# A change to a kernel

A Trainium2 kernel in raw Bass. Each change is traced through the code before it is run; then its result is given, and at the end why.

## The inputs

From the reference program:

~~~python
kernel_name = 'mk_flamingo_gated_d1_seqx_r4_f0c29f'
~~~

The reference program's inputs, by name, type and shape:

~~~text
x: float32 [64, 128, 512]
ctx_2048: float32 [64, 128, 512]
g_xattn: float32 [1]
g_ffn: float32 [1]
L0_xattn_Wh: float32 [4, 128, 128]
L0_xattn_wg_w: float32 [512, 512]
L0_xattn_wo_w: float32 [512, 512]
L0_xattn_gn_gamma: float32 [512]
L0_xattn_gn_beta: float32 [512]
L0_ffn_gate_w: float32 [1408, 512]
L0_ffn_up_w: float32 [1408, 512]
L0_ffn_down_w: float32 [512, 1408]
L0_ffn_gate_s: float32 [1408]
L0_ffn_up_s: float32 [1408]
L0_ffn_down_s: float32 [512]
~~~

## The kernel

This version passes the check below. Parts that the changes do not touch are left out, as marked.

~~~python
import numpy as np
import concourse.bass as bass
from concourse import mybir
from contextlib import ExitStack
B, S, D, H, HD, NI = 64, 128, 512, 4, 128, 11
# ... lines 6 to 12 stand in the diff
    + [f"xl{i}" for i in range(4)]
    + [f"{name}{i}" for name in ("ct", "vst", "wst", "wl", "xa", "x1s", "res", "out") for i in range(2)]
    + ["wys", "wyl", "x2s", "x2l"]
    + ["scr0", "scr1", "wld0", "wld1"]
    + ["ones", "eps", "rs", "rs2", "cthi", "ctlo", "sadd", "p15"]
    + ["wq0", "wq1", "wq2", "sst", "gst"]
    + ["p1", "p2", "p3", "p4", "p5", "p6", "p7", "p1c", "p5c", "sa", "sb", "oph", "hsh"]
    + ["sand", "opt", "opl", "oplp", "hsl", "u2", "c12", "c21", "c22", "ha", "hb"]
    + ["G", "tbx", "tbw", "tb2", "z", "v", "w", "lows", "o", "wo", "gm", "um", "dn"]
    + ["tbxh", "tbwh", "tb2h", "Ghi", "whhi", "cthf", "zhi", "wghi", "vev", "wev", "vhi", "wohi", "tg", "si", "hhi"]
    + ["st", "mv", "xn", "tbxe", "tbwe", "tb2e", "Glo", "whlo", "ctlf", "zlo", "wglo", "acc", "and", "low", "lowm"]
    + ["ad", "ahi", "alo", "flag", "vlo", "wolo", "nm", "nr", "aff", "wm", "wylo", "wyb", "x2b", "x1", "st2", "mv2", "nm2", "xn2", "ds", "h", "hlo"]
    + ["oe", "of"])
class Program:
    def __init__(self, engine, s):
        self.engine, self.s, self.seen = engine, s, {}
    def wait_ge(self, name, value):
        if self.seen.get(name, 0) < value:
            self.seen[name] = value
# ... lines 32 to 39 stand in the diff
def parts_with(m, i, unit):
    n = [k for k, (tile, first, end) in enumerate(PARTS) if tile == i and first <= unit < end][0]
    return len(PARTS) * m + n + 1
def slot_free(p, n):
    g, j = divmod(n, 15)
    if j < 11:
        p.wait_ge("h", 11 * g + j + 1)
    else:
        p.wait_ge("oe", 4 * g + j - 11 + 1)
def gated_layer(nc, x, ctx_t, wh, wh_t, wg, wo, gate_t, up_t, down_t, cols, rows, decay, eye, out):
    f32, f32r, u32, i32 = mybir.dt.float32, mybir.dt.float32r, mybir.dt.uint32, mybir.dt.int32
    ALU = mybir.AluOpType
    ACT = mybir.ActivationFunctionType
    AX = mybir.AxisListType
    stack = ExitStack()
    with stack:
        def sb(name, shape, dt=f32):
            return stack.enter_context(nc.sbuf_tensor(name, shape, dt))
        def f(ap):
            return ap.bitcast(f32)
        at = {}
        def placed(name, shape, dt=f32):
            at[name] = -(-nc.sbuf_base // 32) * 32
            return sb(name, shape, dt)
        def over(name, base, kib, shape, dt=f32):
            return nc.alloc_sbuf_tensor_at(name, shape, dt, offset=at[base] + int(1024 * kib))
        gate = placed("gate", [128, 4, INTER], f32r)
        up = placed("up", [128, 4, INTER], f32r)
        xreg = sb("xreg", [128, NI * 512], f32r)
        wgs = [xreg[:, 2048 * i:2048 * i + 2048].rearrange("p (k n) -> p k n", k=4) for i in range(2)]
        gs_ = [xreg[:, 4096 + 512 * i:4608 + 512 * i].rearrange("p (h n) -> p h n", h=4) for i in range(2)]
        g4 = [xreg[:, 4096 + 512 * i:4608 + 512 * i] for i in range(2)]
        misc = placed("misc", [128, 1216])
        acc = misc[:, 0:512].rearrange("p (h n) -> p h n", h=4)
        stg = misc[:, 512:1216]
        tbuf = misc[:, 0:1024].rearrange("p (t n) -> p t n", t=2)
        wyt = [placed(f"wyt{i}", [128, 4, 256], f32r) for i in range(2)]
        turned = [placed(f"turned{i}", [128, 4, 256]) for i in range(2)]
        wh_first = [turned[0][:, 2 * i:2 * i + 2, :].rearrange("p k (h n) -> p (k h) n", h=2) for i in range(2)]
        down = xreg[:, 0:NI * 512].rearrange("p (i n) -> p i n", i=NI)
        a_sb = [placed(f"a{i}", [128, 512], f32r) for i in range(2)]
        xbuf = placed("xbuf", [128, 2, 512])
        a_parts = [a[:, :].rearrange("p (h n) -> p h n", h=4) for a in a_sb]
        reg = placed("reg", [128, 84 * 256], f32r)
        def part(kib, n, **dims):
            v = reg[:, 256 * kib:256 * kib + n * int(np.prod(list(dims.values())))]
            names = list(dims)
            return v.rearrange(f"p ({' '.join(names)} n) -> p {' '.join(names)} n", **dims)
        xnt = [[part(16 * b + 8 * i, 512, k=4) for i in range(2)] for b in range(2)]
        whs = part(32, 128, q=2, h=4)
        zt = part(36, 512, q=2, h=4)
        ct = [[part(52 + 16 * b + 8 * i, 512, h=4) for i in range(2)] for b in range(2)]
        def wh_and_z(q, h, b):
            at = 8192 + 512 * q + 128 * h
            apart = 1024 + 1536 * q + 384 * h + 128 * b
            return reg[:, at:at + 2 * apart].rearrange("p (a n) -> p a n", a=2)[:, :, 0:128]
        hid = [part(22 * i, 512, i=NI) for i in range(2)]
        vs_later = [part(52 + 4 * i, 512, b=2) for i in range(2)]
        x2t = [part(68 + 8 * i, 512, k=4) for i in range(2)]
        wos = [[reg[:, 256 * kib:256 * kib + 512] for kib in (60, 62, 64, 66)],
               [reg[:, 256 * kib:256 * kib + 512] for kib in (44, 46, 48, 50)]]
        vs_first = [part(36 + 4 * i, 512, b=2) for i in range(2)]
        wyt_first = [part(32 + 2 * i, 128, k=4) for i in range(2)]
        xr = placed("xr", [128, 8, 512])
        xn = placed("xn", [128, 2, 512])
        tmp = sb("tmp", [128, 4, 512])
        raw = placed("raw", [128, 4, 512])
        colsb = sb("colsb", [128, 2 * NI + 10])
        ds = sb("ds", [128, 512])
        nbuf = placed("nbuf", [128, 2, 512])
        ident = sb("ident", [128, 128])
        tg = sb("tg", [128, 2])
        st = sb("st", [128, 4, 6])
        mv = sb("mv", [128, 8, 2])
        rs = sb("rs", [128, 8])
        st2 = sb("st2", [128, 4, 6])
        mv2 = sb("mv2", [128, 8, 2])
        rs2 = sb("rs2", [128, 8])
        lowm = sb("lowm", [128, 1])
        ones = sb("ones", [128, 1])
# ... lines 120 to 163 left out
        G1, G2, U2, S1, S2, S3, S4 = range(7)
# ... lines 165 to 173 left out
        def down_bank(t):
            if t < 4 * NS:
# ... lines 176 to 191 left out
        def py(t):
            if t in (1, 3):
                return banks[0]
            return ptb[:, :, :].rearrange("p k n -> p (k n)") if t % 2 else pyb[:, :]
        def vs_of(p):
            return vs_first if p in (1, 3) else vs_later
        def wyt_of(t):
            if t in (1, 3):
                return wyt_first
            return [w[:, :, 128 * (t % 2):128 * (t % 2) + 128] for w in wyt]
        def wt_of(q):
            return xbuf[:, :, :].rearrange("p t (k n) -> p (t k) n", n=256) if q == 1 else raw[:, 2:4, :].rearrange("p t (k n) -> p (t k) n", n=256)
        def tile_of(pair, t):
            return pair[:, :, 128 * (t % 2):128 * (t % 2) + 128]
        def wo_from(k):
            return xr[:, 4 + k, :] if k < 3 else stg[:, 0:512]
        def x2_pair(q, i):
            return x2t[i][:, :, 256 * (q % 2):256 * (q % 2) + 256]
        s = {name: stack.enter_context(nc.semaphore(f"s_{name}")) for name in SEMAPHORES}
        block = stack.enter_context(nc.Block())
        @block.sync
        def _(e):
            p = Program(e, s)
            def x_load(q):
                if q >= 4:
                    p.wait_ge("xn", 2 * q - 6)
                e.dma_start(xr[:, 2 * q % 8:2 * q % 8 + 2, :], x_v[:, 2 * q:2 * q + 2, :]).then_inc(s[f"xl{q % 4}"], 16)
            def ct_load(g, hp):
                if g == 1:
                    p.wait_ge(*(("ctlf", 2) if hp == 0 else ("ctlo", ctl(0, 3))))
                elif g:
                    p.wait_ge("ctlo", ctl(g - 1, 2 * hp + 1))
                e.dma_start(raw[:, 2 * hp:2 * hp + 2, :],
                            ct_v[:, 2 * hp:2 * hp + 2, 512 * g:512 * g + 512]).then_inc(s[f"ct{hp}"], 16)
            def weights_chunk(g):
                if g >= 8:
                    p.wait_ge(f"scr{g % 2}", 16 * (g // 2))
                src, dst, _ = chunks[g]
                e.dma_start(dst, src).then_inc(s[f"scr{g % 2}"], 16)
            def v_store(t):
                p.wait_ge("vev", t + 1)
                e.dma_start(v_s[:, t, :], tmp[:, 2 + t % 2, :]).then_inc(s[f"vst{t % 2}"], 16)
            def w_store(t):
                p.wait_ge("wev", t + 1)
                e.dma_start(w_s[t // 4, :, t % 4, :], tmp[:, t % 2, :]).then_inc(s[f"wst{t % 2}"], 16)
            def low_load(c, half):
                n = 2 * c + half
                p.wait_ge("and", n)
                at = 1408 * (c - 8) + 704 * half
                e.dma_start(stg[:, :], down_flat[:, at:at + 704]).then_inc(s["lowld"], 16)
            def v_load(q):
                if q:
                    p.wait_ge("vlo", q)
                else:
                    p.wait_ge("ctlo", ctl(NG - 1, 1))
                p.wait_ge("vst0", 16 * (q + 1))
                p.wait_ge("vst1", 16 * (q + 1))
                e.dma_start(raw[:, 0:2, :], v_s[:, 2 * q:2 * q + 2, :]).then_inc(s["vld"], 16)
            def w_load(q):
                if q == 0:
                    p.wait_ge("ctlo", ctl(NG - 1, 3))
                elif q == 1:
                    p.wait_ge("sst", 64)
                    p.wait_ge("sand", 16)
                elif q == 2:
                    p.wait_ge("tbwe", 2)
                else:
                    p.wait_ge("wylo", q - 2)
                p.wait_ge("wst0", 32 * (q // 2 + 1))
                p.wait_ge("wst1", 32 * (q // 2 + 1))
                e.dma_start(wt_of(q), w_s[q // 2, :, :, 256 * (q % 2):256 * (q % 2) + 256]).then_inc(s[f"wl{q % 2}"], 16)
            def down_load(i):
                if i == 0:
                    p.wait_ge("scr0", 96)
                    p.wait_ge("scr1", 96)
                    p.wait_ge("w", B)
                    p.wait_ge("v", B)
                    p.wait_ge("ad", 1)
                rows = slice(384 * i, min(384 * i + 384, INTER))
                e.dma_start(f(down[:, 3 * i:min(3 * i + 3, NI), :]), down_s[rows, :].rearrange("(i p) n -> p i n", p=128)).then_inc(s["dld"], 16)
            def x_again(q):
                if q >= 2:
                    p.wait_ge(f"x1s{q % 2}", 16 * (q // 2))
                else:
                    p.wait_ge("xn", 2 * q + 58)
                    if q:
                        p.wait_ge("ad", 1)
                e.dma_start(xr[:, 2 * (q % 2):2 * (q % 2) + 2, :], x_v[:, 2 * q:2 * q + 2, :]).then_inc(s[f"xa{q % 2}"], 16)
            def x1_store(q):
                p.wait_ge("x1", 2 * q + 2)
                e.dma_start(x1_s[:, 2 * q:2 * q + 2, :], xr[:, 2 * (q % 2):2 * (q % 2) + 2, :]).then_inc(s[f"x1s{q % 2}"], 16)
            def residual(q):
                p.wait_ge(f"x1s{q % 2}", 16 * (q // 2 + 1))
                if q >= 2:
                    p.wait_ge(f"out{q % 2}", 16 * (q // 2))
                else:
                    p.wait_ge("wolo", 4)
                    p.wait_ge("alo", 1)
                e.dma_start(xr[:, 4 + 2 * (q % 2):6 + 2 * (q % 2), :], x1_s[:, 2 * q:2 * q + 2, :]).then_inc(s[f"res{q % 2}"], 16)
            def out_store(q):
                p.wait_ge("of", 2 * q + 2)
                e.dma_start(out_v[:, 2 * q:2 * q + 2, :], xr[:, 4 + 2 * (q % 2):6 + 2 * (q % 2), :]).then_inc(s[f"out{q % 2}"], 16)
            def y_out(q):
                p.wait_ge("wyb", 2 * q - 2)
                if q > 2:
                    p.wait_ge("wyl", 64 * (q - 2))
                e.dma_start(wy_s.rearrange("t p n -> p t n"), tbuf).then_inc(s["wys"], 16)
            def x2_out(q):
                p.wait_ge("x2b", 2 * q - 2)
                e.dma_start(x2_s[q].rearrange("t p n -> p t n"), xbuf[:, :, :]).then_inc(s["x2s"], 16)
            def sums_store(u):
                k, half = divmod(u, 2)
                j0, j1 = ((0, 6), (6, 11))[half]
                p.wait_ge("sadd", 4 * u + 4)
                e.dma_start(ws_s[j0:j1, :, k, S1:S4 + 1, :].rearrange("j p o n -> p j (o n)"),
                            sums[u % 2][:, 0:j1 - j0, :, :].rearrange("p j o n -> p j (o n)")).then_inc(s["sst"], 16)
            def weights_copy(o, k):
                src, row = {G1: (gate_s, 0), G2: (gate_s, 256), U2: (up_s, 256)}[o]
                e.dma_start(ws_s[:, :, k, o, :].rearrange("j p n -> p j n"),
                            src[row + 128 * k:row + 128 * k + 128, :].rearrange("p (j n) -> p j n", n=128)).then_inc(s["gst"], 16)
            def weights_in(n):
                if n < 3:
                    p.wait_ge("sst", 64)
                    p.wait_ge("gst", 96)
                if n == 0:
                    p.wait_ge("o", B // 2)
                if n == 1:
                    p.wait_ge("wylo", B // 2 - 2)
                    p.wait_ge("vlo", B // 2)
                if n == 2:
                    p.wait_ge("x1s0", 16 * (B // 4))
                    p.wait_ge("x1s1", 16 * (B // 4))
                if n >= 3:
                    p.wait_ge("p4", n - 2)
                e.dma_start(f(wbuf[n % 3][:, :, :, :]), ws_s[n % NI]).then_inc(s[f"wq{n % 3}"], 16)
            def pair_in(q):
                p.wait_ge("x2s", 16 * (q - 1))
                if q < 2 * NS + 4:
                    p.wait_ge("wo", B)
                else:
                    p.wait_ge("opl", 5 * ((q - 2 * NS) // 4))
                to = fb if q % 4 < 2 else fa
                blocks_in(x2_s[q], to[:, q % 2, :, :], "x2l")
            def blocks_in(scratch, dst, name):
                src = scratch.rearrange("t (u r) (c a j) -> a r c (t u) j", u=4, c=4, a=4)
                for a in range(4):
                    to = dst[32 * a:32 * a + 32, :, :].rearrange("r c (x j) -> r c x j", j=32)
                    e.dma_start(to, src[a]).then_inc(s[name], 16)
            def y_in(q):
                p.wait_ge("wys", 16 * (q - 1))
                p.wait_ge(*(("wm", q + 2) if q > 2 else ("wm", 4)))
                blocks_in(wy_s, turned[0], "wyl")
            def x2_in(q):
                p.wait_ge("x2s", 16 * (q - 1))
                if q > 2:
                    p.wait_ge("tb2e", q + 2)
                blocks_in(x2_s[q], turned[1], "x2l")
            e.dma_start(xr[:, 0, :], x_v[:, 0, :]).then_inc(s["xf"], 16)
            e.dma_start(xr[:, 1, :], x_v[:, 1, :]).then_inc(s["xl0"], 16)
            e.dma_start(ident[:, :], eye).then_inc(s["eye"], 16)
            e.dma_start(xr[:, 2, :], x_v[:, 2, :]).then_inc(s["xs"], 16)
            e.dma_start(xr[:, 3, :], x_v[:, 3, :]).then_inc(s["xl1"], 16)
            e.dma_start(wh_first[0], wh_t.rearrange("h e d -> e h d")).then_inc(s["whr"], 16)
            e.dma_start(tmp[:, :, :], wg.rearrange("(k p) n -> p k n", p=128)).then_inc(s["wgr"], 16)
            ct_load(0, 1)
            e.dma_start(wh_first[1], wh.rearrange("h d e -> d h e")).then_inc(s["whr2"], 16)
# ... lines 358 to 360 left out
            ct_load(1, 0)
            ct_load(1, 1)
            w_store(0)
            w_store(1)
            x_load(4)
            v_store(0)
            v_store(1)
            weights_chunk(0)
            v_store(2)
            w_store(2)
            v_store(3)
            x_load(5)
            ct_load(2, 0)
            e.dma_start(colsb[:, :], cols).then_inc(s["cols"], 16)
            e.dma_start(ds[:, :], rows).then_inc(s["rows"], 16)
            for g in range(1, NG):
                more = g + 1 < NG
                if g < 12:
                    weights_chunk(g)
                if g <= 8:
                    p.wait_ge(f"scr{(g - 1) % 2}", 16 * ((g - 1) // 2 + 1))
                    p.wait_ge(f"wld{(g - 1) % 2}", 16 * ((g - 1) // 2))
                    _, src, dst = chunks[g - 1]
                    e.dma_start(f(dst), src).then_inc(s[f"wld{(g - 1) % 2}"], 16)
                if more:
                    w_store(4 * g - 1)
                else:
                    v_store(4 * g)
                    v_store(4 * g + 1)
                    w_store(LATE - 1)
                    p.wait_ge("xn", 63)
                    e.dma_start(xr[:, 4:7, :], wo_v[:, 0:3, :]).then_inc(s["wor"], 16)
                    v_store(4 * g + 2)
                    w_load(0)
                    v_load(1)
                    v_store(4 * g + 3)
                    w_load(1)
                    x_again(0)
                    break
                v_store(4 * g)
                ct_load(g + 1, 1)
                if g + 2 < NG:
                    x_load(2 * g + 4)
                v_store(4 * g + 1)
                if g < NG - 2:
                    w_store(4 * g)
                if 10 <= g < 14:
                    low_load(g - 2, 1)
                v_store(4 * g + 2)
                w_store(4 * g + (1 if g < NG - 2 else 0))
                v_store(4 * g + 3)
                if g + 2 < NG:
                    ct_load(g + 2, 0)
                    x_load(2 * g + 5)
                    w_store(4 * g + 2)
                else:
                    v_load(0)
                if g in (7, 9, 12, 14):
                    sums_store((7, 9, 12, 14).index(g))
                if 9 <= g < 13:
                    low_load(g - 1, 0)
                if g == NG - 2:
                    p.wait_ge("xn", 60)
                    e.dma_start(xr[:, 3, :], decay).then_inc(s["dec"], 16)
                    p.wait_ge("and", 24)
                    e.dma_start(stg[:, 0:512], wo_v[:, 3, :]).then_inc(s["wor3"], 16)
            w_store(LATE)
            x_again(1)
            v_load(2)
            w_store(LATE + 1)
            w_store(LATE + 2)
            v_load(3)
            w_store(LATE + 3)
            w_store(LATE + 4)
            w_store(LATE + 5)
            v_load(4)
            for g in range(NS):
                for step in range(15):
                    if step == 0 and g:
                        out_store(2 * g - 1)
# ... lines 441 to 462 stand in the diff
                    if g == 0 and 2 <= step < 6:
                        down_load(step - 2)
                    if g + 1 < NS and step == (9 if g else 10):
                        x2_in(2 * g + 2)
                    if g + 1 < NS and step == (12 if g else 13):
                        x2_in(2 * g + 3)
                    if g == NS - 1:
                        if step == 5:
                            for q in range(4):
                                pair_in(2 * NS + q)
                        if step in (8, 9, 10):
                            weights_in(step - 8)
                    if step == 13:
                        out_store(2 * g)
            out_store(2 * NS - 1)
            for m in range(NP):
                q = 2 * NS + 4 * m
                for j in range(NI):
                    n = NI * m + j
                    if j == 2 and m:
                        out_store(q - 1)
                    if j == 6:
                        residual(q)
                        residual(q + 1)
                    if n and j and n + 2 < NI * NP:
                        weights_in(n + 2)
                    if j == NI - 1 and m + 1 < NP:
                        weights_in(n + 3)
                    if j in (2, 4, 6, 8) and m + 1 < NP:
                        pair_in(q + 3 + j // 2)
                out_store(q)
                residual(q + 2)
                out_store(q + 1)
                residual(q + 3)
                out_store(q + 2)
            p.wait_ge("of", B - 1)
            e.dma_start(out_v[:, B - 2, :], xr[:, 6, :]).then_inc(s["outb"], 16)
            p.wait_ge("of", B)
            e.dma_start(out_v[:, B - 1, :], xr[:, 7, :]).then_inc(s["out1"], 16)
            p.wait_ge("out0", 16 * (B // 4))
            p.wait_ge("out1", 16 * (B // 4))
            p.wait_ge("outb", 16)
        @block.scalar
        def _(e):
            p = Program(e, s)
            def xt_hi(t):
                p.wait_ge("tbx", t + 1)
                e.copy(xt_to(t, 0), bank_x(t)).then_inc(s["tbxh"])
            def z_hi(n):
                p.wait_ge("z", n + 1)
                e.copy(zt[:, 0, n % 4, :], pz[n % 2]).then_inc(s["zhi"])
            def ct_first(h):
                p.wait_ge(f"ct{h // 2}", 16)
                e.copy(ct[0][0][:, h, :], raw[:, h, :]).then_inc(s["cthf"])
            def wg_hi(k):
                p.wait_ge("wgr", 16)
                e.copy(wgs[0][:, k, :], tmp[:, k, :]).then_inc(s["wghi"])
            def v_out(t):
                p.wait_ge("v", t + 1)
                if t >= 2:
                    p.wait_ge(f"vst{t % 2}", 16 * (t // 2))
                else:
                    p.wait_ge("wglo", 3 + t)
                e.copy(tmp[:, 2 + t % 2, :].rearrange("p (h n) -> p h n", h=4), ps[t % 2][:, :, 0, :]).then_inc(s["vev"])
            def w_out(t):
                p.wait_ge("w", t + 1)
                if t >= 2:
                    p.wait_ge(f"wst{t % 2}", 16 * (t // 2))
                else:
                    p.wait_ge("wglo", t + 1)
                e.activation(tmp[:, t % 2, :], pw(t), ACT.Relu).then_inc(s["wev"])
            def v_hi(q):
                p.wait_ge("vld", 16 * (q + 1))
                if q == 0:
                    p.wait_ge("v", B - 4)
                elif q == 1:
                    p.wait_ge("v", B)
                else:
                    p.wait_ge("o", q - 1 if q < 4 else q)
                e.copy(vs_of(q)[0], raw[:, 0:2, :]).then_inc(s["vhi"])
# ... lines 543 to 577 left out
            def norm2_pair(q):
                for t in (2 * q, 2 * q + 1):
# ... lines 580 to 584 left out
                    e.activation(xn[:, t % 2, :], xr[:, t % 4, :], ACT.Identity, bias=nm2[:, t % 8:t % 8 + 1],
                                 scale=rs2[:, t % 8:t % 8 + 1]).then_inc(s["xn2"])
# ... lines 587 to 602 left out
            def operand_hi(m, k):
                o = (A1, B2, A2, T1, T2, T3, T4)[k]
                if k == 0 and m == 0:
                    p.wait_ge("um", NI * NS)
                elif k == 0:
                    p.wait_ge("p4", NI * m)
                if k == 0:
                    p.wait_ge("x2l", 64 * (2 * NS + 4 * m + 2))
# ... lines 611 to 623 left out
            def silu_a(n):
# ... lines 625 to 627 left out
                else:
                    p.wait_ge("hlo", NI * NS)
# ... lines 630 to 635 left out
            def split_hi(m, part):
                i, i0, i1 = PARTS[part]
                t = 4 * NS + 8 * m + i
                p.wait_ge("hb" if i < 4 else "ha", NI * m + i1)
                if t >= 4 * NS + 2:
                    p.wait_ge("dn", t - 1)
                else:
                    p.wait_ge("wo", B)
                    p.wait_ge("wylo", B // 2 - 2)
                    p.wait_ge("tb2e", 2 + 2 * NS)
# ... lines 646 to 741 left out
            for g in range(NS):
                for step in range(15):
                    if 1 <= step <= 11:
                        hidden_hi(11 * g + step - 1)
                    if g + 1 < NS and step == 11:
                        x2_pair_hi(2 * g + 2)
                    if g + 1 < NS and step == 14:
# ... lines 749 to 751 left out
                    for q, piece in pieces(15 * g + step):
                        if piece == 7:
                            wy_pair_hi(q)
                    for q, piece in pieces(15 * g + step):
                        if piece == 0 and q + 1 < B // 2:
                            v_hi(q + 1)
                        if piece == 1:
                            y_normal(2 * q)
                            y_normal(2 * q + 1)
                        if piece == 6:
                            y_pair_affine(q)
                    for q, piece in pieces(15 * g + step):
                        if piece == 10:
                            norm2_pair(q)
                    if g == NS - 1 and step >= 11:
                        for k in ((0, 1, 2), (3,), (4, 5), (6,))[step - 11]:
                            operand_hi(0, k)
            for m in range(NP):
                for j in range(NI):
# ... lines 771 to 775 left out
                    if j in (6, 7, 9, 10):
                        split_hi(m, (6, 7, 9, 10).index(j))
# ... lines 778 to 788 left out
        def _(e):
# ... lines 790 to 844 left out
            def v_lo(q):
                p.wait_ge("vhi", q + 1)
                e.tensor_tensor(vs_of(q)[1], raw[:, 0:2, :], f(vs_of(q)[0]), ALU.subtract).then_inc(s["vlo"])
# ... lines 848 to 895 left out
            def norm2(t):
# ... lines 897 to 901 left out
                e.tensor_scalar(xn[:, t % 2, :], xr[:, t % 4, :], mv2[:, t % 8, 0:1], rs2[:, t % 8:t % 8 + 1],
                                ALU.subtract, ALU.mult).then_inc(s["xn2"])
# ... lines 904 to 906 left out
            def x2_blocks(t):
                p.wait_ge("xn2", t + 1)
# ... lines 909 to 914 left out
            def combine(m, k):
# ... lines 916 to 921 left out
                p.wait_ge("x2l", 64 * (2 * NS + 4 * m + 2))
# ... lines 923 to 958 left out
            def u2(n):
# ... lines 960 to 963 left out
                else:
                    p.wait_ge("um", NI * NS)
# ... lines 966 to 987 left out
            def hidden_b(n):
                p.wait_ge("c22", n + 1)
                p.wait_ge("sb", n + 1)
                if n % NI == 0:
                    p.wait_ge("dn", 4 * NS + 8 * (n // NI))
# ... lines 993 to 1059 left out
            for g in range(1, NG):
# ... lines 1061 to 1071 left out
                else:
                    v_lo(0)
# ... lines 1074 to 1089 left out
                if g in (7, 8, 9, 10, 12, 13, 14):
                    low_sums(*((0, 0), (0, 2), (1, 0), (1, 2), (2, 0), (2, 2), (3, 0))[(7, 8, 9, 10, 12, 13, 14).index(g)])
# ... lines 1092 to 1103 left out
                if g in (7, 8, 9, 10, 12, 13, 14):
                    low_sums(*((0, 1), (0, 3), (1, 1), (1, 3), (2, 1), (2, 3), (3, 2))[(7, 8, 9, 10, 12, 13, 14).index(g)])
            p.wait_ge("acc", B)
            p.wait_ge("dec", 16)
            p.wait_ge("xn", B)
            e.tensor_tensor(xr[:, 7, :].rearrange("p (h n) -> p h n", h=4), acc,
                            xr[:, 3, :].rearrange("p (h n) -> p h n", h=4), ALU.mult).then_inc(s["ad"])
            p.wait_ge("ad", 1)
            e.scalar_tensor_tensor(xr[:, 7, :], xr[:, 7, :], -1.0, xr[:, 7, :], ALU.mult, ALU.max).then_inc(s["ad"])
            p.wait_ge("ad", 2)
            e.tensor_scalar(a_sb[0][:, :], xr[:, 7, :], 1.0, None, ALU.max).then_inc(s["ahi"])
            p.wait_ge("ahi", 1)
            e.scalar_tensor_tensor(a_sb[1][:, :], xr[:, 7, :], 1.0, f(a_sb[0][:, :]), ALU.max,
                                   ALU.subtract).then_inc(s["alo"])
            p.wait_ge("and", 24)
            p.wait_ge("sand", 16)
            e.tensor_reduce(lowm[:, :], lowacc[:, :].bitcast(i32), AX.X, ALU.max).then_inc(s["lowm"])
            wo_lo(0)
            wo_lo(1)
            p.wait_ge("lows", 1)
            e.tensor_copy(flag[:, :], ptb[0:1, 0, 0:1]).then_inc(s["flag"])
            y_stats(0)
            y_stats(1)
            y_normal(0)
            v_lo(1)
            y_normal(1)
            wo_lo(2)
            wo_lo(3)
            wy_mul(0)
            y_stats(2)
            wy_lo(0)
            y_stats(3)
            y_normal(2)
            wy_mul(1)
            y_normal(3)
            wy_lo(1)
            x1(0)
            wy_mul(2)
            stats2(0)
            wy_lo(2)
            v_lo(2)
            wy_mul(3)
            norm2(0)
            x1(1)
            wy_lo(3)
            stats2(1)
            x1(2)
            stats2(2)
            norm2(1)
            x2_lo(0)
            x1(3)
            stats2(3)
            norm2(2)
            x2_lo(1)
            norm2(3)
            x2_lo(2)
            x2_lo(3)
            y_stats(4)
            y_stats(5)
            v_lo(3)
            p.wait_ge("rows", 16)
            p.wait_ge("tg", 1)
            e.tensor_scalar(ds[:, :], ds[:, :], tg[:, 1:2], None, ALU.mult).then_inc(s["ds"])
            for g in range(NS):
                for step in range(15):
                    if 1 <= step <= 11:
                        hidden(g, step - 1)
                    if step == 0 and g:
                        finish(4 * g - 1)
                    if step >= 12:
                        finish(4 * g + step - 12)
                    if g + 1 < NS and step == 11:
                        x2_pair_lo(2 * g + 2)
                    if g + 1 < NS and step == 14:
                        x2_pair_lo(2 * g + 3)
                    if g == NS - 1 and step >= 11:
                        prepare(0, step - 11)
                    for q, piece in pieces(15 * g + step):
                        t = 2 * q
                        if piece == 11:
                            x2_blocks(t)
# ... lines 1185 to 1198 stand in the diff
                            x1(t)
                            stats2(t)
                            x1(t + 1)
                            stats2(t + 1)
            for m in range(NP):
                t = 4 * NS + 8 * m
                finish(t - 1)
                if m:
                    combine(m, 3)
                for j in range(NI):
                    n = NI * m + j
                    if j:
                        c21(n - 1)
                    u2(n)
                    if m and j == 0:
                        operand_lo(m, 6)
                    if j:
                        hidden_a(n - 1)
                    c12(n)
                    c22(n)
                    hidden_b(n)
                c21(n)
                hidden_a(n)
                for i in range(7):
                    finish(t + i)
                    if m + 1 < NP:
                        prepare_beside(m + 1, i)
            finish(B - 1)
        @block.gpsimd
        def _(e):
            p = Program(e, s)
            powers = [0]
            def power(dst, var, eps, name):
                e.tensor_scalar(dst, var, eps, None, ALU.add).then_inc(s["eps"])
                powers[0] += 1
                p.wait_ge("eps", powers[0])
                e.tensor_tensor(dst, dst, nhalf[:, 0:dst.shape[-1]], ALU.pow).then_inc(s[name])
            def minus_mean(dst, mean, std, name):
                e.tensor_tensor(dst, mean, std, ALU.mult).then_inc(s["eps"])
                powers[0] += 1
                p.wait_ge("eps", powers[0])
                e.tensor_scalar(dst, dst, -1.0, None, ALU.mult).then_inc(s[name])
            def rstd(t):
                p.wait_ge("mv", t + 1)
                power(rs[:, t % 8:t % 8 + 1], mv[:, t % 8, 1:2], 1e-5, "rs")
            def y_rstd(t):
                p.wait_ge("mv", B + t + 1)
                power(rs[:, t % 8:t % 8 + 1], mv[:, t % 8, 1:2], 1e-3, "rs")
            def y_rstd_pair(q):
                i = 2 * q % 8
                p.wait_ge("mv", B + 2 * q + 2)
                power(rs[:, i:i + 2], mv[:, i:i + 2, 1], 1e-3, "rs")
                p.wait_ge("rs", B + q + 3)
                minus_mean(nm[:, i:i + 2], mv[:, i:i + 2, 0], rs[:, i:i + 2], "nm")
            def rstd2(t):
                p.wait_ge("mv2", t + 1)
                power(rs2[:, t % 8:t % 8 + 1], mv2[:, t % 8, 1:2], 1e-5, "rs2")
            def rstd2_pair(q):
                i = 2 * q % 8
                p.wait_ge("mv2", 2 * q + 2)
                power(rs2[:, i:i + 2], mv2[:, i:i + 2, 1], 1e-5, "rs2")
                p.wait_ge("rs2", q + 3)
                minus_mean(nm2[:, i:i + 2], mv2[:, i:i + 2, 0], rs2[:, i:i + 2], "nm2")
            def ct_split(g, h):
                p.wait_ge(f"ct{h // 2}", 16 * (g + 1))
                if g >= 2:
                    p.wait_ge("v", 4 * g - 4)
                hi, lo = ct[g % 2][0][:, h, :], ct[g % 2][1][:, h, :]
                e.tensor_copy(hi, raw[:, h, :]).then_inc(s["cthi"])
                p.wait_ge("cthi", ctl(g, h))
                e.tensor_tensor(lo, raw[:, h, :], f(hi), ALU.subtract).then_inc(s["ctlo"])
            def wy_pair_lo(q):
                p.wait_ge("tbwh", q + 3)
                e.tensor_tensor(wyt[1][:, :, :], wt_of(q), f(wyt[0][:, :, :]), ALU.subtract).then_inc(s["wylo"])
            def weight_sums(n):
                u, o = divmod(n, 4)
                k, half = divmod(u, 2)
                cols = (slice(0, 768), slice(768, INTER))[half]
                g1, g2, u1, u2 = [f(w[:, i, cols]).rearrange("p (j n) -> p j n", n=128)
                                  for w, i in ((gate, k), (gate, 2 + k), (up, k), (up, 2 + k))]
# ... lines 1279 to 1297 left out
            def split_lo(m, part):
                i, i0, i1 = PARTS[part]
                t = 4 * NS + 8 * m + i
# ... lines 1301 to 1351 left out
            def attention(n):
                for q, piece in pieces(n):
                    if piece == 0:
                        y_rstd_pair(q)
                    if piece == 7:
                        wy_pair_lo(q)
                    if piece == 9:
                        rstd2_pair(q)
            for g in range(NS):
                for step in range(15):
# ... lines 1362 to 1367 left out
                    if g == NS - 1 and step == 11:
                        operand_lo(0, 1)
                        operand_lo(0, 2)
            for m in range(NP):
                for j in range(NI):
                    p15(NI * m + j)
                    if j in (6, 7, 9, 10):
                        split_lo(m, (6, 7, 9, 10).index(j))
# ... lines 1376 to 1380 left out
        def _(e):
# ... lines 1382 to 1456 left out
            def x2_t(t):
                p.wait_ge("xn2", t + 1)
# ... lines 1459 to 1527 left out
            def fourth(exact, n):
                p.wait_ge("c22", n + 1)
                p.wait_ge("opl", 5 * (n // NI) + 5)
                half_sum(exact, bank_p6[n % 2], wbuf[n % 3], U2, T4, 4, 6).then_inc(s["p4"])
            def seven(exact, n):
# ... lines 1533 to 1540 left out
                else:
                    p.wait_ge("h", NI * NS)
                if j == 0:
                    p.wait_ge("opl", 5 * m + 1)
                add(p1, G1, A1, 0, 2).then_inc(s["p1"])
                if n >= 2:
                    p.wait_ge("c12", n - 1)
                else:
                    p.wait_ge("oe", 4 * NS - 1 + n)
# ... lines 1550 to 1564 left out
                add(p1, G2, A2, 2, 4).then_inc(s["p2"])
# ... lines 1566 to 1571 left out
            def down_of(exact, t):
                if t < 4 * NS + 2:
# ... lines 1574 to 1576 left out
                m, tile = divmod(t - 4 * NS, 8)
# ... lines 1578 to 1583 left out
            def ffn(exact):
                first_groups(exact)
                for m in range(NP):
                    for j in range(NI):
                        seven(exact, NI * m + j)
                    for t in range(4 * NS + 8 * m, 4 * NS + 8 * m + 8):
                        down_of(exact, t)
            def first_groups(exact):
                for g in range(NS):
                    for step in range(15):
                        for q, piece in pieces(15 * g + step):
                            if piece == 0 and q > 3:
                                o(q)
                            if piece == 9:
# ... lines 1598 to 1762 left out
~~~

## The check

Each version is built for the chip and then run in the instruction-level simulator with its race detector on. The run must end, and the outputs must be finite and agree with the reference within bounds. A version can fail by a data race, a semaphore race, a deadlock, NaN or inf, wrong values, a read of memory that it has not written, or a refusal by the build. The simulator fills memory that was never written with NaN and refuses most reads of bytes that still belong to an earlier tile. The race detector takes semaphore waits and drains, with what follows from them, as order. Queue order serves between TensorE's matmuls and transposes, except in the row-tile case below; on another engine it does not order a compute instruction's write after an earlier compute instruction's read, whatever the distance. It also counts as data races, when nothing orders them, two engines on one PSUM bank and 32-partition quadrant, reads included; two matmuls from different row tiles of one tiling mode into one bank and quadrant; and two Pool instructions in which different Q7 cores both read or both write the same 16 partitions, the cores being counted from each operand's start partition. A wait on an engine's compute instruction covers its earlier compute instructions. Most reads of SBUF or PSUM bytes last written under another tensor's name are refused, padding included.

## Change 1, to the kernel above

~~~diff
--- before.py
+++ after.py
@@ -6,7 +6,7 @@
 INTER = NI * 128
 NG = B // 4
 LATE = B - 6
-NS = 8
+NS = 6
 NP = (NG - NS) // 2
 SEMAPHORES = (
     ["xf", "xs", "eye", "whr", "whr2", "wgr", "cols", "rows", "dec", "wor", "wor3", "dld", "outb", "lowld", "vld"]
@@ -32,8 +32,9 @@
             self.engine.wait_ge(self.s[name], value)
 def ctl(g, h):
     return 4 * g + h - 1
+COPIES = [(0, 14), (1, 7), (1, 14), (2, 7), (2, 14), (3, 14)]
 def first_step(q):
-    return 7 * (q - 3) // 2 + 1 if q > 3 else 2 * q - 6
+    return 17 * (q - 3) // 7 + 1 if q > 3 else 2 * q - 6
 def pieces(n):
     return [(q, n - first_step(q)) for q in range(2, B // 2) if 0 <= n - first_step(q) <= 12]
 PARTS = [(0, 0, 5), (1, 0, 5), (0, 5, 9), (1, 5, 9), (0, 9, NI), (1, 9, NI)] + [(i, *part) for i in range(2, 8) for part in ((0, 5), (5, NI))]
@@ -441,22 +442,26 @@
                     if step == 4:
                         residual(2 * g)
                         residual(2 * g + 1)
-                    if 1 <= g <= 6 and step == 14:
-                        weights_copy((G1, G2, U2)[(g - 1) // 2], (g - 1) % 2)
+                    if (g, step) in COPIES:
+                        n = COPIES.index((g, step))
+                        weights_copy((G1, G2, U2)[n // 2], n % 2)
+                    for q, piece in pieces(15 * g + step):
+                        if piece == 1 and 2 < q < B // 2 - 2:
+                            v_load(q + 2)
                     for q, piece in pieces(15 * g + step):
                         if piece == 12:
                             x2_out(q)
                             x1_store(q)
                         if piece == 3:
                             y_out(q)
-                        if piece == 2 and 2 < q < B // 2 - 2:
-                            v_load(q + 2)
                         if piece == 4:
                             y_in(q)
+                    for q, piece in pieces(15 * g + step):
+                        if piece == 7:
+                            x_again(q)
+                    for q, piece in pieces(15 * g + step):
                         if piece == 5:
                             w_load(q)
-                        if piece == 7:
-                            x_again(q)
                     if g == 0 and step == 1:
                         x1_store(0)
                         x1_store(1)
@@ -1185,14 +1190,14 @@
                             x2_blocks(t + 1)
                         if piece == 7:
                             wy_pair_mul(q)
-                        if piece == 1 and q + 1 < B // 2:
-                            v_lo(q + 1)
                         if piece == 2:
                             y_blocks(t)
                             y_blocks(t + 1)
                         if piece == 0:
                             y_stats(t)
                             y_stats(t + 1)
+                            if q + 1 < B // 2:
+                                v_lo(q + 1)
                     for q, piece in pieces(15 * g + step):
                         t = 2 * q
                         if piece == 9:
~~~

### Trace

1. The diff, hunk by hunk.
 a. `NS = 8` becomes 6, so `NP = (NG - NS) // 2` goes from 4 to 5. This touches the group loops, `pair_in`, `weights_in`, and every wait written with NS or NP.
 b. `COPIES` is new. `first_step` changes from `7 * (q - 3) // 2 + 1` to `17 * (q - 3) // 7 + 1`, which retimes every piece of the pairs after 3 on every engine.
 c. Sync loop: `weights_copy` now follows `COPIES` (DRAM `ws_s`, `gst`). `v_load(q + 2)` moves from piece 2 to piece 1, ahead of the stores (`raw[:, 0:2]`, `vld`). `x_again` (piece 7; `xr`, `xa*`, `x1s*`) moves into its own loop after the stores. `w_load` moves to a last loop.
 d. Vector loop: `v_lo(q + 1)` moves from piece 1 to piece 0, after `y_stats`.

2. Totals for hunk a. NG = 64 // 4 = 16. Six groups of four tiles plus five passes of eight give 24 + 40 = 64 tiles. The last pair has `first_step(31)` = 17*28//7 + 1 = 69, so its piece 12 falls on step 81, inside 15*6 = 90. No buffer shape printed depends on NS, so no space sum is needed.

3. Hunk b, the copies. Do they read the scratch before it is written? The first is at (0, 14). Before it, at g = 0 step 2, `down_load(0)` runs `p.wait_ge("scr0", 96)` and `p.wait_ge("scr1", 96)` on the same queue, so all twelve chunks have landed. Six entries give `gst` = 96, the value `weights_in` waits for, and (3, 14) precedes step 8 of group 5. This closes.

4. Hunk c, `v_load` at piece 1. For q = 10, `v_load(12)` waits `vlo` >= 12, which is `v_lo(11)`. Vector issues that at piece 0 of q = 10, and `v_hi(11)` is on Scalar at piece 0 too, waiting `o` >= 11, which Tensor's `o(10)` at piece 0 supplies. Its data, `v_load(11)`, came at piece 1 of q = 9. The range `2 < q < B // 2 - 2` is 3..29, giving loads 5..31. With `v_load(0)` to `v_load(4)` before the loop, each pair is loaded once. The move of `v_lo` matches, because `vlo` still follows `vhi`. No cycle here among the printed lines.

5. Late waits of the last group. `pair_in(12..15)` at step 15*5 + 5 = 80 waits `wo` >= 64. The last pair's piece 9 is at step 69 + 9 = 78, and its inputs from Sync, `y_out` at step 72 and `y_in` at step 73, are already issued. `weights_in(2)` at step 85 waits `x1s0`, `x1s1` >= 256; sixteen stores of each parity are issued by step 81. `x2_in(2g + 2)`: for g = 0, pair 2 has piece 12 at step 10 and `x2_in(2)` comes later in that same step; for g = 1, pair 4 has piece 12 at 15 and `x2_in(4)` is at 24. These close.

6. The new spacing, by hand. `first_step` for q = 2..13:
 - 2: -2, 3: 0
 - 4: 17//7 + 1 = 3
 - 5: 34//7 + 1 = 5
 - 6: 51//7 + 1 = 8
 - 7: 68//7 + 1 = 10
 - 8: 85//7 + 1 = 13
 - 9: 102//7 + 1 = 15
 - 10: 119//7 + 1 = 18
 - 11: 136//7 + 1 = 20
 - 12: 153//7 + 1 = 22
 - 13: 170//7 + 1 = 25

 Two pairs apart the distance is 5 up to q = 11, but from 10 to 12 it is 22 - 18 = 4. The old formula gave exactly 7 for q > 5.

7. Does `x_again` still find its store issued? The load writes `xr[:, 2 * (q % 2):2 * (q % 2) + 2, :]`, which pair q - 2 used, and for q >= 2 it runs `p.wait_ge(f"x1s{q % 2}", 16 * (q // 2))`. The increment comes from `x1_store`, 16 each, issued on this same Sync queue at piece 12 (and for pairs 0 and 1 at g = 0, step 1).
 - q = 4: load at 3 + 7 = 10, wait `x1s0` >= 32. `x1_store(2)` has piece 12 at -2 + 12 = 10. Same step, and the store loop now comes before the `x_again` loop, so it is met.
 - q = 11: load at 27, wait `x1s1` >= 16*5 = 80. `x1_store(9)` is at 15 + 12 = 27. Same step, met.
 - q = 12: load at 22 + 7 = 29, wait `x1s0` >= 16*6 = 96. The stores of even pairs are 0, 2, 4, 6, 8, 10. `x1_store(8)` is at 25, making 80. `x1_store(10)` is at 18 + 12 = 30, one step later.

8. Can that wait be met some other way? `Program.wait_ge` drops a wait only if `seen` already holds the value. The last wait seen on `x1s0` is for q = 10, value 80, below 96, so it is emitted. At step 29 (g = 1, step 14) Sync stops until `x1s0` reaches 96, and the missing sixteen come from a DMA that Sync itself issues at step 30. The left-out lines include no part of the Sync group loop, and every printed increment of `x1s*` is in `x1_store`. The Trainium skill, on DMA, has any semaphore wait happen on the issuing sequencer before dispatch, so a later `dma_start` of this queue cannot go out past the blocked wait. This is a self-dependence on one queue, independent of timing.

9. The same gap recurs: q = 19 has 17*16//7 + 1 = 39 against `first_step(17)` = 35, again 4, and q = 26 likewise (56 against 52). The first encounter is q = 12.

10. The other moved line, `w_load` at piece 5, waits `wylo` >= q - 2. For q = 12 (step 27) that is `wy_pair_lo(10)`, Pool piece 7 at step 25; for gap 4 or 5 the supplier's step, two pairs before, is first(q-2) + 7, at or below first(q) + 3. `wst*` are all issued before the group loop. This closes. `y_in` waits `wys` from `y_out`, one piece earlier, which also closes.

11. Weighing. The copies, the V loads and the totals close on printed waits. The reordering of `x_again` after the stores suits the gap of 5 but not the gap of 4, which first occurs at pair 12. There Sync waits for a store that stands behind the wait on its own queue, on every schedule. Races in left-out lines remain only possible, while this halt is certain. The run should stop with Sync at `x1s0` >= 96 and the other engines starving behind it.

Verdict before the run: it deadlocks (chance of passing: 3 in 100).

### Result

The version deadlocked.

~~~text
DeadlockException: Deadlock detected!
simulate(): machine quiescent with 52 timeline(s) still parked — deadlock:
  core 0 I-13441: parked on SemWait { wait: SyncWait { sync_type: semaphore, id: 242, ant_name: Some("s_h"), wait_mode: sem_ge_imm, wait_value: Some(24), wait_reg: None }, receive_overhead_ns: 29 }
  core 0 I-2743: par
~~~

## Trying a fix

Steps 7 and 8 found this fault. The cut message shows only a waiter for `s_h` >= 24, the increment of `hidden(2, 1)` at step 32. That fits Vector likely stopped at step 31, where piece 9 of pair 12 needs the missing `x_again(12)`. Every two-pair gap must be 5.

~~~diff
--- before.py
+++ after.py
@@ -35,5 +35,5 @@
 COPIES = [(0, 14), (1, 7), (1, 14), (2, 7), (2, 14), (3, 14)]
 def first_step(q):
-    return 17 * (q - 3) // 7 + 1 if q > 3 else 2 * q - 6
+    return (5 * q - 14) // 2 if q > 3 else 2 * q - 6
 def pieces(n):
     return [(q, n - first_step(q)) for q in range(2, B // 2) if 0 <= n - first_step(q) <= 12]
~~~

Pairs 4 to 11 keep their steps, and every later two-pair gap is 5, so each `x_again` meets its store in the same step, after it. Pair 31 starts at step 70: piece 9 falls on 79, before `pair_in` at 80, and piece 12 on 82, before `weights_in(0)` at 83. The pattern repeats every 15 steps, in phase with the groups. The remaining risk is an unseen fault in the last group or in the fifth pass, so passing is likely but not certain. Chance of passing: 77 in 100.

The patched version passed the check.

The run confirms that the deadlock is gone; the patched version was not run on a chip. The patch cures the fault and gives up one step, as pair 31 starts at 70. "must be 5" is false: at least 5 suffices. "each `x_again`" is too wide: loads 2 and 3 come at steps 5 and 7, after stores at step 1. The Vector stop was a guess at a left-out body.

## Why change 1 failed

A load at piece 7 that waits for a store at piece 12 of the same queue needs the two pairs to start at least five steps apart. The rule comes from the code's issue order and from the Trainium skill's DMA page: semaphore waits happen on the issuing sequencer before dispatch. Before the change, the old formula's two-pair gap, 6 at pair 4 and at least 7 after it, protected these lines. A chip would hang too (not run).

The trace in hindsight. The verdict was right. Steps 6 to 8 decided it and recount correctly, as do the recurrences in step 9. Step 10 is false where it says "that is `wy_pair_lo(10)`, Pool piece 7 at step 25". The total `B // 2 - 2` = 30 shows that `wylo` counts pairs 2 to 31, so `wylo` >= 10 is `wy_pair_lo(11)`, at step 20 + 7 = 27, the same step as the load. The bound on "the supplier's step, two pairs before" is wrong for the same reason: the supplier is one pair before, and first(q - 1) + 7 is at or below first(q) + 5. That supplier is on Pool, not behind the load on Sync's own queue, and its step is at or below the load's, so that wait was no fault. Steps 4 and 5 lean on left-out bodies for what `o` and `wo` count.

To carry over. When a schedule formula with integer division is compressed, take the smallest gap over all indices, not the first few, and compare it with the distance between a wait and the same queue's issue of the DMA that satisfies it.
